# A change to a kernel

A Trainium2 kernel in Tile. Each change is traced through the code before it is run; then its result is given, and at the end why.

## The inputs

From the reference program:

~~~python
kernel_name = 'mk_conv_seq_d2_conv_nchw64_a5f704'
~~~

The reference program's inputs, by name, type and shape:

~~~text
x: float32 [8, 64, 64, 64]
L0_conv_wq: float32 [64, 64]
L0_conv_bq: float32 [64]
L0_conv_wk: float32 [64, 64]
L0_conv_bk: float32 [64]
L0_conv_wv: float32 [64, 64]
L0_conv_bv: float32 [64]
L1_conv_move1: float32 [1, 64, 1, 1]
L1_conv_w1: float32 [64, 64, 1, 1]
L1_conv_cb1: float32 [64]
L1_conv_gamma1: float32 [64]
L1_conv_beta1: float32 [64]
L1_conv_rm1: float32 [64]
L1_conv_rv1: float32 [64]
L1_conv_move3: float32 [1, 64, 1, 1]
L1_conv_w3: float32 [64, 64, 3, 3]
L1_conv_cb3: float32 [64]
L1_conv_gamma3: float32 [64]
L1_conv_beta3: float32 [64]
L1_conv_rm3: float32 [64]
L1_conv_rv3: float32 [64]
L1_conv_move5: float32 [1, 64, 1, 1]
L1_conv_w5: float32 [64, 64, 5, 5]
L1_conv_cb5: float32 [64]
L1_conv_gamma5: float32 [64]
L1_conv_beta5: float32 [64]
L1_conv_rm5: float32 [64]
L1_conv_rv5: float32 [64]
L1_conv_gw: float32 [64, 16]
L1_conv_gb: float32 [64]
~~~

## The kernel

This version passes the check below. Parts that the changes do not touch are left out, as marked.

~~~python
from contextlib import ExitStack
import concourse.bass as bass
import concourse.tile as tile
from concourse import mybir
from concourse._compat import with_exitstack
from concourse.masks import make_identity
F32 = mybir.dt.float32
BF16 = mybir.dt.bfloat16
I32 = mybir.dt.int32
AF = mybir.ActivationFunctionType
ALU = mybir.AluOpType
AX = mybir.AxisListType
PSUM = bass.MemoryType.PSUM
P = 128
C = 64
HH = 64
N = HH * HH
KS = (1, 3, 5)
QB = 512
NQ = N // QB
NK = N // P
ROWS = QB // HH
SPLIT = [slice(0, 224), slice(224, QB)]
H = C
BN_EPS = 1e-5
TAPS = [[(r, c) for r in range(k) for c in range(k)] for k in KS]
FIRST = [0, 1, 10, 35]
DRAM_TILES = (5, 11, 17, 23)
# ... lines 29 to 34 stand in the diff
    n_pairs = x.shape[0] * x.shape[1] // P
    xf = x.rearrange("b c h w -> (b c) (h w)")
    of = out.rearrange("b c h w -> (b c) (h w)")
    img = [slice(0, C), slice(C, P)]
    cp = ctx.enter_context(tc.tile_pool(name="const", bufs=1))
    xp = ctx.enter_context(tc.tile_pool(name="xp", bufs=2))
    bp = ctx.enter_context(tc.tile_pool(name="blocks", bufs=10))
    ep = ctx.enter_context(tc.tile_pool(name="ep", bufs=5))
    fp = ctx.enter_context(tc.tile_pool(name="fp", bufs=1))
    sm = ctx.enter_context(tc.tile_pool(name="small", bufs=2))
    dp = ctx.enter_context(tc.tile_pool(name="dram", bufs=2, space=bass.MemoryType.DRAM))
    ps_s = ctx.enter_context(tc.tile_pool(name="ps_s", bufs=2, space=PSUM))
    ps_a = ctx.enter_context(tc.tile_pool(name="ps_a", bufs=1, space=PSUM))
    ps_m = ctx.enter_context(tc.tile_pool(name="ps_m", bufs=2, space=PSUM))
    def m_tile(name):
        return ps_m.tile([P, QB], F32, tag="m", name=name)
    def x_tile(name):
        return xp.tile([P, N], F32, tag="x", name=f"x_{name}")
    def load_x(name, rows, queues=(nc.sync,)):
        xt = x_tile(name)
        for c in range(4):
            cols = bass.ts(c, N // 4)
            queues[c % len(queues)].dma_start(out=xt[:, cols], in_=xf[rows, cols])
        return xt
    wqv_s = cp.tile([P, P + 21], F32, tag="wqv", name="wqv_s")
    wq_s, vec = wqv_s[:, 0:P], wqv_s[:, P:]
    wk_s = cp.tile([P, P], F32, tag="wk", name="wk_s")
    wv_s = cp.tile([P, P], F32, tag="wv", name="wv_s")
    gw_s = cp.tile([P, P], F32, tag="gw", name="gw_s")
    w_all = xp.tile([P, 35 * C], F32, tag="x", name="w_all")
    w_tap = xp.tile([P, FIRST[3], C], F32, tag="v", name="w_tap")
    nc.scalar.dma_start(out=wqv_s, in_=wqv)
    nc.sync.dma_start(out=wk_s, in_=wk)
    xt = load_x("0", slice(0, P), (nc.sync, nc.scalar, nc.sync, nc.sync))
    nc.sync.dma_start(out=wv_s, in_=wv)
    taps = [slice(0, C), slice(C, 10 * C), slice(10 * C, 35 * C)]
    def load_weights():
        nc.vector.memset(w_all[:, 0:1], 0.0)
        for n in (0, 1, 2):
            for h in range(2):
                nc.sync.dma_start(
                    out=w_all[img[h], taps[n]], in_=(w1, w3, w5)[n].rearrange("o i a b -> o (i a b)")
                )
        for h in range(2):
            nc.sync.dma_start(out=w_tap[img[h]], in_=wtap)
        nc.sync.dma_start(out=gw_s, in_=gw)
    move, cb, gamma = vec[:, 0:3], vec[:, 3:6], vec[:, 6:9]
    beta, rm, rv = vec[:, 9:12], vec[:, 12:15], vec[:, 15:18]
    bq_s, bv_s, gb_s = vec[:, 18:19], vec[:, 19:20], vec[:, 20:21]
    ones = cp.tile([P, P], F32, tag="ones", name="ones")
    nc.vector.memset(ones, 1.0)
    ident = cp.tile([P, P], F32, tag="ident", name="ident")
    make_identity(nc, ident)
    wu = cp.tile([P, P], F32, tag="wu", name="wu")
    nc.gpsimd.memset(wu, 0.0)
    rec = cp.tile([P, 8], F32, tag="rec", name="rec")
    fit = cp.tile([P, 2, n_pairs * (NQ + 1) + 1], F32, tag="fit", name="fit")
    lim = cp.tile([P, 3], F32, tag="lim", name="lim")
    nc.vector.memset(lim[:, 0:1], -LOW)
    nc.vector.memset(lim[:, 1:2], HIGH)
    wt = cp.tile([P, FIRST[3], C], BF16, tag="wt", name="wt")
    wc = {
        k: cp.tile([P, k + 3, k * C], BF16, tag=f"wc{k}", name=f"wc{k}") for k in KS[1:]
    }
    pads = [k // 2 for k in KS]
    W3, W5 = HH + 2, HH + 4
    sy = [[]] + [
        [
            cp.tile([P, HH + k - 1, HH + k - 1], BF16, tag=f"s{k}", name=f"s{k}")
        ]
        for k in KS[1:]
    ]
    for t, pad in [(t, pad) for ts, pad in zip(sy, pads) for t in ts]:
        nc.gpsimd.memset(t[:, 0:pad, :], 0.0)
        nc.gpsimd.memset(t[:, HH + pad :, :], 0.0)
        nc.gpsimd.memset(t[:, pad : HH + pad, 0:pad], 0.0)
        nc.gpsimd.memset(t[:, pad : HH + pad, HH + pad :], 0.0)
    mm = cp.tile([P, P], F32, tag="mm", name="mm")
    kb = cp.tile([P, 1], F32, tag="kb", name="kb")
    bv2 = cp.tile([P, 1], F32, tag="bv2", name="bv2")
    ngb = cp.tile([P, 1], F32, tag="ngb", name="ngb")
    inv = cp.tile([P, 3], F32, tag="inv", name="inv")
    def warm(n):
        t = m_tile("warm")
        for _ in range(n):
            nc.tensor.matmul(t[:, 0:P], ones, ones, start=True, stop=True)
    def projection():
        t = m_tile("mm_p")
        nc.tensor.matmul(t[:, 0:P], wq_s, wk_s, start=True, stop=True)
        nc.vector.tensor_copy(mm, t[:, 0:P])
    def key_bias():
        t = m_tile("kb_p")
        nc.tensor.matmul(t[:, 0:1], wk_s, bq_s, start=True, stop=True)
        nc.vector.tensor_copy(kb, t[:, 0:1])
    def vectors():
        nc.vector.tensor_scalar(inv, rv, BN_EPS, None, ALU.add)
        nc.vector.tensor_scalar(bv2, bv_s, 2.0, None, ALU.mult)
        nc.vector.tensor_scalar(ngb, gb_s, -1.0, None, ALU.mult)
        nc.scalar.activation(inv, inv, AF.Sqrt)
        nc.scalar.activation(lim[:, 2:3], ones[:, 0:1], AF.Exp)
    sf = cp.tile([P, 3], F32, tag="sf", name="sf")
    nm = cp.tile([P, 3], F32, tag="nm", name="nm")
    def weight_mean(n):
        one = slice(n, n + 1)
        nc.vector.tensor_reduce(nm[:, one], w_all[:, taps[n]], AX.X, ALU.add, negate=True)
        nc.vector.tensor_scalar(nm[:, one], nm[:, one], 1.0 / (C * KS[n] ** 2), None, ALU.mult)
    def weight_scale(n):
        one = slice(n, n + 1)
        nc.vector.tensor_reduce(
            sf[:, one], w_all[:, taps[n]], AX.X, ALU.add, apply_absolute_value=True
# ... lines 145 to 150 left out
    def norms():
        nc.vector.reciprocal(inv, inv)
# ... lines 153 to 159 left out
        nc.vector.tensor_reduce(shift, sh3, AX.X, ALU.add)
    diag = cp.tile([C, 3, C], F32, tag="diag", name="diag")
    nmb = cp.tile([P, 3, C], F32, tag="nmb", name="nmb")
    def mean_rows():
        for n in range(3):
            nc.vector.tensor_scalar(diag[:, n, :], ident[0:C, 0:C], nm[0:C, n : n + 1], None, ALU.mult)
    def mean_rows_out():
        pm = m_tile("nmb_p")
        nc.tensor.matmul(
            pm[:, 0 : 3 * C], ones[0:C, :], diag.rearrange("p n c -> p (n c)"), start=True, stop=True
        )
        nc.vector.tensor_copy(nmb, pm[:, 0 : 3 * C].rearrange("p (n c) -> p n c", c=C))
    def centre(n):
        ws = w_tap[:, FIRST[n] : FIRST[n + 1], :]
        nc.vector.tensor_tensor(
            ws, ws, nmb[:, n : n + 1, :].broadcast_to([P, len(TAPS[n]), C]), ALU.add
# ... lines 176 to 181 left out
        at = FIRST[k // 2] + k * r
# ... lines 183 to 211 left out
    class Pair:
        def __init__(self, name, xt):
            self.name, self.x = name, xt
            self.dma = nc.sync.dma_start
            self.xs = sm.tile([P, 8], F32, tag="xs", name=f"xs_{name}")
# ... lines 217 to 219 left out
        def tile(self, pool, tag, i, shape=(P, QB), dtype=F32):
            return pool.tile(list(shape), dtype, tag=tag, name=f"{tag}_{self.name}_{i}")
        def mean_part(self, c, cols, scalar=False):
            if scalar:
                junk = sm.tile([P, N // 4], BF16, tag="cl", name=f"mean_{self.name}_{c}")
                nc.scalar.activation(
                    junk[:, 0 : cols.stop - cols.start],
                    self.x[:, cols],
                    AF.Identity,
                    accum_out=self.xs[:, c : c + 1],
                )
            else:
                nc.vector.tensor_reduce(self.xs[:, c : c + 1], self.x[:, cols], AX.X, ALU.add)
        def mean_sum(self, parts=4):
            self.xm = self.tile(sm, "xm", 0, (P, 1))
            nc.vector.tensor_reduce(self.xm, self.xs[:, 0:parts], AX.X, ALU.add)
        def mean_scores(self):
            self.pm = m_tile(f"pm_{self.name}")
            for b in range(2):
                nc.tensor.matmul(
                    self.pm[img[b], 0:1], mm[img[b], img[b]], self.xm[img[b]], start=True, stop=True
                )
        def mean_scores_out(self):
            self.mx = self.tile(sm, "mx", 0, (P, 1))
            nc.vector.tensor_scalar(self.mx, self.pm[:, 0:1], 1.0 / N, None, ALU.mult)
        def minus_mean_scores(self):
            self.nmx = self.tile(sm, "nmx", 0, (P, 1))
            nc.vector.tensor_scalar(self.nmx, self.pm[:, 0:1], -1.0 / N, None, ALU.mult)
        def value_tiles(self):
            self.v = self.tile(xp, "v", 0, (P, NK, P))
            wx = self.wx = self.tile(sm, "wx", 0, (P, C + 2))
            for b in range(2):
                nc.vector.tensor_copy(wx[img[b], 0:C], wv_s[img[b], img[b]])
        def value_weights(self, tiles=True):
            if tiles:
                self.value_tiles()
            else:
                nc.vector.tensor_scalar(
                    self.wx[:, C + 1 : C + 2], self.pm[:, 0:1], -1.0 / (8 * N), None, ALU.mult
                )
            nc.vector.tensor_tensor(self.wx[:, C : C + 1], self.mx, kb, ALU.add)
        def early_queries(self, qb):
            q = self.q[qb] = self.tile(sm, "q", qb)
            nc.vector.tensor_copy(q[img[0]], self.pq[0][img[0]])
            nc.scalar.copy(q[img[1]], self.pq[1][img[1]])
        def early_values(self):
            pv = self.pv = acc_banks(f"pv_{self.name}_e")
            for i in range(4):
                for h in range(2):
                    for b in range(2):
                        nc.tensor.matmul(
                            pv[b][img[h], i * C : (i + 1) * C],
                            self.x[img[b], bass.ds(i * P + h * H, H)],
                            self.wx[img[b], 0:C],
                            start=True,
                            stop=True,
                        )
        def early_values_out(self):
            for b in range(2):
                nc.scalar.copy(
                    self.v[:, 0:4, img[b]], self.pv[b][:, 0 : 4 * C].rearrange("p (t c) -> p t c", c=C)
                )
        def early_columns(self, i0):
            if i0 == 0:
                self.add = self.tile(sm, "add", 0, (P, 2, 4, 2))
            pb = misc_banks(f"pb_{self.name}_e{i0}")
            for i in range(2):
                for h in range(2):
                    for b in range(2):
                        nc.tensor.matmul(
                            pb[b][img[h], 2 * i : 2 * i + 2],
                            self.x[img[b], bass.ds((i0 + i) * P + h * H, H)],
                            self.wx[img[b], C : C + 2],
                            start=True,
                            stop=True,
                        )
            for b in range(2):
                nc.vector.tensor_copy(
                    self.add[:, b, i0 : i0 + 2], pb[b][:, 0:4].rearrange("p (t c) -> p t c", c=2)
                )
        def early_exponentials(self, ps, j):
            e = ep.tile([P, 2, QB], F32, tag="e", name=f"e_{self.name}_e{j}")
            for b in range(2):
                nc.scalar.activation(
                    e[:, b, :], ps[:, b, :], AF.Exp, scale=1.0 / 8.0, bias=self.add[:, b, j, 1:2]
                )
            return e
        def early_unary(self):
            self.eu = self.tile(sm, "eu", 0, (P, 2, NK))
            nc.scalar.activation(self.eu[:, :, 0:4], self.add[:, :, :, 0], AF.Exp)
        def mean_to_queries(self, qb):
# ... lines 311 to 339 stand in the diff
            nc.vector.tensor_tensor(
                tv,
                self.v[:, 4 * g : 4 * g + 4, :].rearrange("p t (b c) -> p b t c", b=2),
                self.eu[:, :, 4 * g : 4 * g + 4].unsqueeze(3).broadcast_to([P, 2, 4, C]),
                ALU.mult,
            )
            if g == 0:
                self.vu = t
            else:
                if g == 1:
                    old, self.vu = self.vu, self.tile(fp, "vu", 0)
                else:
                    old = self.vu
                nc.vector.tensor_tensor(self.vu, old, t, ALU.add)
        def unary_sum(self):
            for w in (2 * P, P):
                nc.vector.tensor_tensor(
                    self.vu[:, 0:w], self.vu[:, 0:w], self.vu[:, w : 2 * w], ALU.add
# ... lines 358 to 373 stand in the diff
        def shifted_unary(self):
            u = self.tile(sm, "u", 0, (P, 1))
            nc.vector.tensor_tensor(u, self.mx, kb, ALU.add)
            for b in range(2):
                nc.vector.tensor_scalar(wu[img[b], img[b]], ones[img[b], 0:C], u[img[b]], None, ALU.mult)
            us = self.tile(sm, "us", 0, (P, NQ))
            ux = self.tile(sm, "ux", 0, (P, NQ))
            um = self.tile(sm, "um", 0, (P, NQ))
            def logits(nb, again):
                pu = m_tile(f"pu_{self.name}_{nb}_{again}")
                nc.tensor.matmul(pu, wu, self.x[:, bass.ts(nb, QB)], start=True, stop=True)
                return pu
            for nb in range(NQ):
                nc.vector.tensor_reduce(um[:, nb : nb + 1], logits(nb, 0), AX.X, ALU.max)
            top = self.tile(sm, "top", 0, (P, 1))
            nc.vector.tensor_reduce(top, um, AX.X, ALU.max, negate=True)
            for nb in range(NQ):
                one = slice(nb, nb + 1)
                eu = self.tile(sm, "cl", f"e{nb}")
                nc.scalar.activation(eu, logits(nb, 1), AF.Exp, bias=top, accum_out=us[:, one])
                nc.vector.scalar_tensor_tensor(
                    eu, eu, 1.0, self.x[:, bass.ts(nb, QB)], ALU.mult, ALU.mult, accum_out=ux[:, one]
                )
            su = self.tile(sm, "su", 1, (P, 1))
            xu = self.tile(sm, "xu", 0, (P, 1))
            nc.vector.tensor_reduce(su, us, AX.X, ALU.add)
            nc.vector.tensor_reduce(xu, ux, AX.X, ALU.add)
            nc.vector.reciprocal(su, su)
            nc.vector.tensor_tensor(xu, xu, su, ALU.mult)
            po = m_tile(f"pw_{self.name}")
            nc.tensor.matmul(po[:, 0:1], wv_s, xu, start=True, stop=True)
            self.ou = self.tile(sm, "ou", 0, (P, 1))
            nc.vector.tensor_tensor(self.ou, po[:, 0:1], bv2, ALU.add)
        def check(self, r, i, sides=(0, 1)):
            w = r.shape[-1]
            for side in sides:
                if w <= 8:
                    junk = self.tile(sm, "ck", f"{i}_{side}", (P, 8), BF16)
                else:
                    junk = self.tile(fp, "rc", f"ck_{i}_{side}", dtype=BF16)
                nc.scalar.activation(
                    junk[:, 0:w],
                    r,
                    AF.Sign,
                    bias=lim[:, side : side + 1],
                    scale=1.0 - 2.0 * side,
                    accum_out=fit[:, side, i : i + 1],
                )
        def query_tiles(self, qb, two=None):
            self.pq = (two or misc_banks)(f"pq_{self.name}_{qb}")
        def queries(self, qb, b):
            nc.tensor.matmul(
                self.pq[b][img[b], :],
                mm[img[b], img[b]],
                self.x[img[b], bass.ts(qb, QB)],
                start=True,
                stop=True,
            )
        def queries_out(self, qb):
            q = self.q[qb] = self.tile(sm, "q", qb)
            nc.vector.tensor_scalar(q[img[0]], self.pq[0][img[0]], self.mx[img[0]], None, ALU.subtract)
            nc.scalar.activation(q[img[1]], self.pq[1][img[1]], AF.Identity, bias=self.nmx[img[1]])
        def copy_x(self, qb, row):
            self.xc = self.tile(fp, "xc", qb, (P, SPLIT[1].stop - SPLIT[1].start))
            for b in range(2):
                c = SPLIT[1 - b]
                nc.sync.dma_start(
                    out=self.xc[img[1 - b], 0 : c.stop - c.start],
                    in_=xf[row + b * C : row + b * C + C, qb * QB + c.start : qb * QB + c.stop],
                )
        def split_queries(self, qb, b, h):
            c = SPLIT[h]
            w = c.stop - c.start
            data = self.x[img[b], bass.ts(qb, QB)][:, c] if h == b else self.xc[img[h], 0:w]
            nc.tensor.matmul(
                self.pq[h][img[b], 0:w], mm[img[h], img[h]], data, start=True, stop=True
            )
        def split_queries_out(self, qb):
            q = self.q[qb] = self.tile(sm, "q", qb)
            data = [self.pq[h][:, 0 : c.stop - c.start] for h, c in enumerate(SPLIT)]
            nc.vector.tensor_scalar(q[:, SPLIT[0]], data[0], self.mx, None, ALU.subtract)
            nc.scalar.activation(q[:, SPLIT[1]], data[1], AF.Identity, bias=self.nmx)
        def scores(self, qb, j, neg=None, part=(slice(0, QB), 1), exp=True):
            cols, n = part
            w = cols.stop - cols.start
            name = f"{self.name}_{qb}_{cols.start}_{j}"
            ps = ps_s.tile([P, 2, QB], F32, tag="s", name=f"ps_{name}")
# ... lines 461 to 472 left out
            if neg is not None:
                for b in range(2):
                    nc.tensor.matmul(ps[:, b, :], ones[img[b], :], neg[img[b], :], start=False, stop=True)
            e = ep.tile([P, 2, QB], F32, tag="e", name=f"e_{name}")[:, :, 0 : n * w]
            nc.scalar.activation(e, ps[:, :, 0 : n * w], AF.Exp, scale=1.0 / 8.0)
            return e
        def weighted(self, qb, j, e, part=(slice(0, QB), 1)):
            cols, n = part
            w = cols.stop - cols.start
            if j == 0:
                self.acc[qb] = acc_banks(f"acc_{self.name}_{qb}_{cols.start}")
            for t in range(n * j, n * j + n):
                at = (t - n * j) * w
                for b in range(2):
                    for h in range(2):
                        nc.tensor.matmul(
# ... lines 489 to 492 left out
                            stop=(t == NK - 1),
                        )
        def summed(self, qb, j, e, dram=False, begin=nc.vector):
# ... lines 496 to 499 left out
            elif j == 1:
                self.es[qb] = self.tile(sm, "es", qb, (P, 2, QB))[:, :, 0 : e.shape[-1]]
# ... lines 502 to 504 left out
        def weighted_out(self, qb, cols=slice(0, QB)):
# ... lines 506 to 508 left out
            nc.scalar.copy(self.o[qb][0][:, cols], acc[0][:, 0:w])
# ... lines 510 to 536 left out
        def fold_last(self, qb):
            t = self.parts[:, 0, :]
            nc.vector.tensor_reduce(
                rec, t.rearrange("p (k i) -> p k i", i=32), AX.X, ALU.add
            )
            nc.vector.reciprocal(rec, rec)
            nc.vector.transpose(out=self.rc, in_=rec.unsqueeze(2).broadcast_to([P, 8, 32]))
        def spread(self, qb):
# ... lines 545 to 547 left out
            for b in range(2):
                nc.sync.dma_start(
                    out=self.r[qb][img[b], :],
                    in_=rows[2 * b : 2 * b + 2, :].rearrange("s c -> (s c)").unsqueeze(0).broadcast_to([C, QB]),
# ... lines 552 to 559 left out
        def sums_wide(self, qb, part=(slice(0, QB), 1), more=None):
            cols, n = part
            w = cols.stop - cols.start
            sums = m_tile(f"su_{self.name}_{qb}_{cols.start}")
# ... lines 564 to 567 left out
            for i, e in enumerate(data):
                for b in range(2):
                    nc.tensor.matmul(
                        sums[img[b], 0:w],
                        ones[:, 0:C],
# ... lines 573 to 577 left out
        def reciprocals_wide(self, qb, cols):
            if cols.start == 0:
                self.r[qb] = self.tile(fp, "r", qb)
            for a in range(cols.start, cols.stop, P):
                c = slice(a, min(a + P, cols.stop))
                sums, at = self.sums_p
                nc.vector.reciprocal(self.r[qb][:, c], sums[:, c.start - at : c.stop - at])
# ... lines 585 to 589 left out
        def finish(self, qb, cols=slice(0, QB)):
            x2 = self.x2[qb][:, cols]
            nc.vector.tensor_tensor(x2, x2, self.r[qb][:, cols], ALU.mult)
            nc.vector.scalar_tensor_tensor(
                x2, x2, self.ou, self.x[:, bass.ts(qb, QB)][:, cols], ALU.add, ALU.add
            )
        def added_out(self, qb, cols):
            acc, w = self.acc.pop(qb), cols.stop - cols.start
            o = self.o[qb][0][:, cols]
            nc.scalar.copy(o, acc[0][:, 0:w])
            nc.vector.tensor_tensor(self.x2[qb][:, cols], o, acc[1][:, 0:w], ALU.add)
        def check_block(self, qb, side):
            self.check(rec, int(self.name) * NQ + qb, (side,))
        def join_blocks(self):
            y = [self.tile(sm, "cl", f"j{p}", (P, 2 * QB), BF16) for p in (P, C)]
            self.joint = y, self.tile(sm, "es", "j", (P, 2 * QB))
            for i in range(2):
                cols = bass.ts(i, QB)
                self.y1[NQ - 2 + i] = [t[:, cols] for t in y]
                self.s[NQ - 2 + i] = self.joint[1][:, cols]
        def signs(self, qb, r0=0, r1=ROWS, copy=None):
            if qb not in self.y1:
                self.y1[qb] = [
                    sm.tile([p, QB], BF16, tag=f"y{p}", bufs=4, name=f"y{p}_{self.name}_{qb}")
# ... lines 614 to 617 left out
            (copy or self.dma)(out=y[1][img[0], cols], in_=y[0][img[1], cols])
# ... lines 619 to 629 left out
        def begin_lines(self):
            t, at, self.lines = self.tile(fp, "vu", "lines", (P, 2 * QB), BF16), 0, []
# ... lines 632 to 637 left out
        def row_sums(self, n, y0, y1):
# ... lines 639 to 645 left out
            with nc.allow_low_precision(reason="sums of 64 signs"):
                nc.vector.tensor_reduce(out[:, :, pad], src[:, :, pad : pad + HH], AX.X, ALU.add)
            for d in range(1, pad + 1):
                if d == 1:
                    old = out[:, :, pad : pad + 1].broadcast_to([P, nr, 2])
# ... lines 651 to 658 left out
        def gate_lines(self):
            n_rows = N // HH - L0
            self.zl = m_tile(f"zl_{self.name}")
# ... lines 662 to 672 left out
        def gate_lines_out(self):
            n_rows = N // HH - L0
            self.gl = self.tile(sm, "mx", "gl", (P, 1))
            z = self.zl[:, 0 : 3 * n_rows].rearrange("p (k r) -> p k r", k=3)
            junk = self.tile(fp, "xc", "gl", (P, 3, n_rows))
            nc.vector.scalar_tensor_tensor(
                junk, z, 1.0, scale.unsqueeze(2).broadcast_to([P, 3, n_rows]), ALU.mult, ALU.mult, accum_out=self.gl
# ... lines 680 to 692 left out
        def combine(self, k, y, d, f, t):
            tt, stt = nc.vector.tensor_tensor, nc.vector.scalar_tensor_tensor
            w = HH + k - 1
            def pairs(rows, r):
# ... lines 697 to 710 left out
            if k == 5:
# ... lines 712 to 715 left out
                def first():
                    tt(f[:, 0], pairs(d, 1), pairs(d4, 3), ALU.subtract)
                    tt(f[:, 1], pairs(d4, 1), pairs(d, 3), ALU.subtract)
                    tt(f[:, 2], pairs(d4, 1), pairs(d4, 3), ALU.subtract)
                def second():
                    stt(f[:, 2], pairs(y, 3), -9.0, f[:, 2], ALU.mult, ALU.add)
                    tt(f[:, 3], pairs(d4, 0), pairs(d4, 4), ALU.add)
                def third():
                    stt(ends(f), pairs(d, 2), -17.0, f[:, 3], ALU.mult, ALU.add)
# ... lines 725 to 732 left out
            def differences():
                tt(d[:, 0:8, :], y[:, 0:8, :], y[:, 2:10, :], ALU.subtract)
                stt(f[:, 0], pairs(y, 1), -4.0, pairs(y, 3), ALU.mult, ALU.add)
                plus_minus(0, one(0, 1), None, one(0, 0))
            def last():
                a = pairs(d, 1)
# ... lines 739 to 742 left out
                stt(ends(f), pairs(d, 0), 4.0, pairs(d, 2), ALU.mult, ALU.subtract)
# ... lines 744 to 750 left out
        def rows3(self, qb):
            y = sy[1][0][:, qb * ROWS : qb * ROWS + 10, :]
            rows = self.tile(fp, "o0", f"d3_{qb}", (P, 14, W3), BF16)
            f = rows[:, 10:14, :].rearrange("p (q f) w -> p q (f w)", q=2).unsqueeze(1)
# ... lines 755 to 790 left out
        def sum_tile(self, qb):
            return bp.tile([P, QB], F32, tag="sb", bufs=9, name=f"sb_{self.name}_{qb}")
        def gap_column(self):
            if self.gap is None:
                self.gap, self.n_gaps = self.tile(sm, "gap", 0, (P, 2 * NQ)), 0
# ... lines 796 to 800 left out
        def hold(self, z, i, n, by, vector=False):
            if self.t is None:
                tile_ = self.tile(fp, "pt", 0, (P, 14, 2 * HH))
                self.t = tile_[:, 0:8, :]
                self.pairs = tile_[:, 8:14, :].rearrange("p (k q) (i w) -> p k q i w", q=2, i=2)
# ... lines 806 to 813 left out
        def sums_of_pairs(self):
            t = self.t.rearrange("p (k s) (q w) -> p k s q w", s=2, w=HH)
            for r, op in enumerate((ALU.add, ALU.subtract)):
                nc.vector.tensor_tensor(
                    self.pairs[:, :, :, r, :], t[:, 0:3, 0], t[:, 0:3, 1], op
                )
        def odd_powers(self):
            for n, by in ((1, 2.0), (2, 0.5)):
                d = self.pairs[:, n, :, 1, :]
# ... lines 823 to 831 left out
        def add_pair(self, qb, n):
            sv = self.s[qb].rearrange("p (q i r) -> p q i r", q=2, i=2)
            x = self.pairs[:, n].rearrange("p q i w -> p q (i w)")
            for i, by in enumerate(((-4.0, -4.0), (1.0, 4.0), (1.0, 0.25))[n]):
                gap = dict(accum_out=self.gap_column()) if n == 2 else {}
# ... lines 837 to 858 left out
        def convs_out(self, rows, z, n):
            r0, nr, _ = rows
# ... lines 861 to 870 left out
            for h in range(len(z[n])):
                gap = dict(accum_out=self.gap_column()) if n == 2 and h == 1 else {}
# ... lines 873 to 906 left out
        def gate_mean(self):
            self.ga, self.gl = self.tile(sm, "ga", 0, (P, 1)), None
            nc.vector.tensor_reduce(self.ga, self.gap[:, 0 : self.n_gaps], AX.X, ALU.add)
# ... lines 910 to 913 left out
        def gate_logits(self):
            self.pg = m_tile(f"pg_{self.name}")
# ... lines 916 to 928 left out
        def gate_out(self):
            self.gt = self.tile(sm, "gt", 0, (P, 1))
            nc.scalar.activation(self.gt, self.pg[:, 0:1], AF.Exp, bias=ngb, scale=-1.0 / N)
            nc.vector.tensor_scalar(self.gt, self.gt, 1.0, None, ALU.add)
            nc.vector.reciprocal(self.gt, self.gt)
# ... lines 934 to 939 left out
    def mix(q, c, one=None, two=None):
        seqs = {}
        for b in range(2):
            own, copy = [], []
            if q is not None:
                own += ["q", None, None, None]
            if c is not None:
                t1, t3, t5 = [[(n, i) for i in range(KS[n] ** 2)] for n in range(3)]
                half0, half1 = (own, copy) if b == 0 else (copy, own)
# ... lines 949 to 953 left out
            seqs[b, b], seqs[b, 1 - b] = own, copy
        if c is not None:
            p, rows = c
            z, name = {}, f"{p.name}_{rows[0]}"
# ... lines 958 to 965 left out
        for at in range(max(len(seq) for seq in seqs.values())):
            for (b, h), seq in sorted(seqs.items(), key=lambda item: (item[0][0] != item[0][1], item[0])):
# ... lines 968 to 974 left out
                if n not in z:
                    z[n] = (one_bank, one, two)[n](f"z{n}_{name}")[0 : max(n, 1)]
# ... lines 977 to 985 left out
    def mix_rows(q, c):
# ... lines 987 to 990 left out
        if c is not None:
            p, (r0, _, y) = c
# ... lines 993 to 1009 left out
        for _, h, b, (n, i, _) in order:
            if n == ("q",):
                q[0].split_queries(q[1], b, h)
            elif n == (1,):
                if left[n] == 2:
                    p.z1 = m_tile(f"z{p.name}_{qb}_1")
                p.conv_tap((r0, ROWS, y), [[p.z1]], b, 0, 0, 0, True, True)
            else:
                if banks5 is None:
                    banks5 = score_banks(f"z{p.name}_{qb}_5")
                if n[0] == 3:
                    if acc is None:
                        acc = acc_banks(f"z{p.name}_{qb}_3")
                    z = acc[n[1] // 4][:, bass.ts(n[1] % 4, 2 * HH)]
                elif n[1] in (4, 5):
                    z = banks5[0][:, bass.ts(n[1] - 4, 2 * HH)]
                elif n[1] < 4:
                    z = banks5[1][:, bass.ts(n[1], 2 * HH)]
                else:
                    if ends is None:
                        ends = m_tile(f"z{p.name}_{qb}_5e")
                    z = ends[:, bass.ts(n[1] - 6, 2 * HH)]
                p.row_product(z, b, *n, i)
            left[n] -= 1
            if left[n] > 0:
                continue
            if n == ("q",):
                q[0].split_queries_out(q[1])
            elif n == (3, 5):
                p.hold(acc[1][:, 0 : 4 * HH], 6, 2, 0, True)
            elif n == (5, 3):
                p.hold(banks5[0][:, 0 : 4 * HH], 4, 2, 2)
            elif n == (3, 3):
                p.hold(acc[0], 0, 4, 0)
        if c is not None:
            p.join(ends[:, 0 : 4 * HH], 6, 2)
            p.join(banks5[1], 0, 4)
    def one_bank(name):
        return [m_tile(name)]
    def banks(pool, tag):
        def two(name):
            t = pool.tile([P, 2, QB], F32, tag=tag, name=name)
            return [t[:, 0, :], t[:, 1, :]]
        return two
    quarters = [slice(c * N // 4, (c + 1) * N // 4) for c in range(4)]
    score_banks = banks(ps_s, "s")
    def score_tiles(name):
        return [ps_s.tile([P, 2, QB], F32, tag="s", name=f"{name}_{h}")[:, 0, :] for h in range(2)]
    def acc_banks(name):
        return [ps_a.tile([P, QB], F32, tag=f"acc{h}", name=f"{name}_{h}") for h in range(2)]
    def misc_banks(name):
        return [m_tile(f"{name}_{h}") for h in range(2)]
    def rows_of(pr):
        return slice(pr * P, (pr + 1) * P)
    def attend(pairs, early):
        pending = None
        n_blocks = n_pairs * NQ
        def block(g):
            return pairs[g // NQ], g % NQ
        def rows(g):
            return pairs[g // NQ], pairs[g // NQ].rows(g % NQ)
        def plan(g):
            at = {}
            def put(i, f, *a):
                at.setdefault(i, []).append((f, a))
            pr, qb = divmod(g, NQ)
            def nx():
                return pairs[pr + 1]
            if g >= 1:
                p, b = block(g - 1)
                put(0, p.weighted_out, b)
                put(0, p.send, b)
                put(0, p.gather, b)
            def both():
                q = block(g + 1) if g + 1 < n_blocks else None
                mix_rows(q, rows(g - 3) if g >= 3 else None)
            if g >= 1:
                put(0, both)
            if qb == 4 and pr + 1 < n_pairs:
                put(1, lambda: nx().mean_scores())
                put(1, lambda: nx().mean_scores_out())
                put(1, lambda: nx().minus_mean_scores())
                put(2, lambda: nx().value_weights())
            if qb == 0 and pr >= 1 or g == 1:
                put(1 if pr else 3, pairs[g // NQ].unary_end)
                put(1 if pr else 3, pairs[g // NQ].unary_out)
            if g == 1:
                put(5, mean_rows_out)
            if g >= 3:
                p3, b3 = block(g - 3)
                put(1, p3.begin_rows, b3)
                put(2, p3.sums_of_pairs)
                put(3, p3.odd_powers)
                put(3, p3.end_products, b3)
                put(4, p3.add_pair, b3, 0)
                put(8, p3.add_pair, b3, 1)
                put(9, p3.add_pair, b3, 2)
            if g >= 1:
                put(5, p.fold_first, b)
                put(6, p.fold, b)
                put(7, p.fold_last, b)
                put(8, p.spread, b)
                put(9, p.check_block, b, 0)
                put(11, p.check_block, b, 1)
                last = g == n_blocks - 1
                put(11 if last else 13, p.added, b)
                put(13 if last else 15, p.finish, b)
                put(15 if last else 16, p.signs_wide, b, 2)
                put(16 if last else 18, p.signs_wide, b, 1)
                put(17 if last else 20, p.signs, b)
            if g + 2 < n_blocks:
                put(2, lambda: block(g + 2)[0].copy_x(block(g + 2)[1], (g + 2) // NQ * P))
            if 2 <= g < n_blocks - 1:
                p2, b2 = block(g - 2)
                for i in range(5):
                    put(18 + i, p2.row_step, b2, 5, i)
                put(22, p2.row_copies, 5)
                for i in range(2):
                    put(23 + i, p2.row_step, b2, 3, i)
                put(24, p2.row_copies, 3)
            if g == n_blocks - 4:
                put(14, p.copy_tile)
            if g == n_blocks - 2:
                put(22, p.begin_lines)
                put(24, p.row_sums, 2, L0 - pads[2], 48)
                put(26, p.row_sums, 1, L0 - pads[1], 48)
            if qb == 2 and pr >= 1:
                put(11, pairs[pr - 1].gate_mean)
                put(13, pairs[pr - 1].gate)
            if qb in (2, 3) and pr >= 1:
                for i in range(NQ // 2):
                    put((15, 12)[qb - 2] + 4 * i, pairs[pr - 1].store, NQ // 2 * (qb - 2) + i, rows_of(pr - 1))
            if g == 0:
                for i in range(NQ):
                    if i > 0:
                        put(4 * i - 1, pairs[0].values, i)
                    put(4 * i + 1, pairs[0].unary_part, i)
                put(31, pairs[0].unary_sum)
                for i, n in enumerate((2, 1, 0)):
                    put(8 + 8 * i, weight_mean, n)
                    put(12 + 8 * i, weight_scale, n)
                put(28, mean_rows)
            if g == 1:
                for i, n in enumerate((2, 1, 0)):
                    put(7 + 3 * i, centre, n)
                    put(8 + 3 * i, weight_signs, n)
                for i, f in enumerate(weight_combinations(5) + weight_combinations(3)):
                    put(17 + 2 * i, f)
            if g == 2:
                put(10, norms)
            if pr + 1 < n_pairs:
                if qb == 2:
                    def begin():
                        pairs[pr + 1] = Pair(str(pr + 1), x_tile(str(pr + 1)))
                    def load(cols):
                        nc.sync.dma_start(out=nx().x[:, cols], in_=xf[rows_of(pr + 1), cols])
                    put(1, begin)
                    for c in range(8):
                        put(9 + 2 * c, load, bass.ts(c, N // 8))
                if qb == 3:
                    for c in range(8):
                        cols = slice(c * QB, (c + 1) * QB)
                        put(14 + 2 * c, lambda c=c, cols=cols: nx().mean_part(c, cols, True))
                    put(30, lambda: nx().mean_sum(8))
                if qb >= 4:
                    for h in range(2):
                        i = 2 * (qb - 4) + h
                        put(14 + 8 * h, lambda i=i: nx().values(i))
                        put(17 + 8 * h, lambda i=i: nx().unary_part(i))
                    if qb == NQ - 1:
                        put(28, lambda: nx().unary_sum())
            if g == n_blocks - 1:
                put(1, pairs[-1].join_blocks)
            return at
        def plan_last():
            at, (first, _) = {}, PARTS
            for i, steps in plan(n_blocks - 1).items():
                at[i * QB // first[0].stop] = steps
            def put(i, f, *a):
                at.setdefault(i, []).append((f, a))
            p, b = pairs[-1], NQ - 1
# ... lines 1191 to 1196 left out
            put(NK, p.weighted_out, b, cols)
            put(NK + 1, p.added, b, cols)
            put(NK + 1, p.sums_wide, b, first)
            put(NK + 1, p.reciprocals_wide, b, cols)
            put(NK + 2, p.finish, b, cols)
            put(NK + 3, lambda: p.check(p.r[b][:, cols], n_blocks - 1))
            put(NK + 4, p.signs_wide, b, 2, 0, r1)
            put(NK + 5, p.signs_wide, b, 1, 0, r1)
            put(NK + 6, p.signs, b, 0, r1)
            return at
        for g in range(n_blocks):
            pr, qb = divmod(g, NQ)
            last = g == n_blocks - 1
            at = plan_last() if last else plan(g)
            p = pairs[pr]
            parts = PARTS if last else ((slice(0, QB), 1),)
            steps = [(part, j) for part in parts for j in range(NK // part[1])]
# ... lines 1214 to 1225 left out
        p, b = pairs[-1], NQ - 1
# ... lines 1227 to 1236 left out
        halves = p.rows(NQ - 3), p.joint_rows(0, ROWS)
        one, three, five, out1, add = p.last_rows(halves, z1, z3, z5)
# ... lines 1239 to 1248 left out
        for side in range(2):
            p.check(p.r[b][:, cols], n_pairs * (NQ + 1), (side,))
# ... lines 1251 to 1255 left out
        nb_ = sm.tile([P, 1], F32, tag="nb", name="nb")
        nc.vector.tensor_reduce(nb_, fit, AX.XY, ALU.add)
        nc.vector.tensor_scalar(nb_, nb_, n_pairs * (16.0 * NQ + 2.0) - 16.0 + 2 * QB, None, ALU.is_equal)
# ... lines 1259 to 1273 left out
        pb = m_tile("pb")
        nc.tensor.matmul(pb[:, 0:1], ones, nb_, start=True, stop=True)
        run(five[6:])
        add(1, 1)
        good = sm.tile([P, 1], I32, tag="good", name="good")
        nc.vector.tensor_copy(good, pb[:, 0:1])
        p.gate_out()
        by = sm.tile([P, 1], F32, tag="nb", name="by")
        nc.vector.tensor_tensor(by, scale[:, 2:3], p.gt, ALU.mult)
        for i in range(NQ - 3):
            p.store(i, rows_p, parts=2 if i == 0 else 1)
        for h in range(2):
            add(2, h)
            p.store(NQ - 3 + h, rows_p)
        w = QB // 2
        _, z3 = (ps_s.tile([P, 2, QB], F32, tag="s", name=f"z{p.name}_{n}") for n in ("none", "7_3"))
        z1, z5 = m_tile(f"z{p.name}_7_1"), acc_banks(f"z{p.name}_7_5")
# ... lines 1291 to 1293 left out
        _, three, five, _, add = p.last_rows(halves, None, [z3[:, h, 0:w] for h in range(2)], [z[:, 0:w] for z in z5])
        run(three)
        run(five)
        s = p.s[NQ - 1]
# ... lines 1298 to 1300 left out
        nc.vector.scalar_tensor_tensor(s, s, p.gt, p.x2[NQ - 1], ALU.mult, ALU.add)
# ... lines 1302 to 1341 left out
    with tc.If(n_good < P):
        neg = fp.tile([P, QB], F32, tag="t5", name="neg")
        nc.vector.memset(neg, 0.0)
        with tc.For_i(0, n_pairs * P, P) as row:
# ... lines 1346 to 1356 left out
            for g in range(NQ):
                p.values(g, unary=False)
            for qb in range(NQ):
                mix((p, qb), None)
                for h in range(QB // P):
                    part = sm.tile([P, 2, NQ], F32, tag="part", name=f"part_{qb}_{h}")
                    for kb_ in range(NQ):
                        ps = ps_s.tile([P, 2, QB], F32, tag="s", name=f"px_{qb}_{h}_{kb_}")
# ... lines 1365 to 1372 left out
                        nc.vector.tensor_reduce(part[:, :, kb_], ps, AX.X, ALU.max)
                    nm = sm.tile([P, 2], F32, tag="nmx", name=f"nmx_{qb}_{h}")
                    nc.vector.tensor_reduce(nm, part, AX.X, ALU.max, negate=True)
                    pn = m_tile(f"pn_{qb}_{h}")
                    for b in range(2):
                        nc.tensor.matmul(
                            pn[C * b : C * b + 1, 0:P], nm[:, b : b + 1], ident, start=True, stop=True
# ... lines 1380 to 1383 left out
                for j in range(NK):
# ... lines 1385 to 1393 left out
            for qb in range(NQ):
                for n in (1, 2):
                    p.signs_wide(qb, n)
            for qb in range(NQ):
# ... lines 1398 to 1401 left out
            for qb in range(NQ):
# ... lines 1403 to 1452 left out
~~~

## The check

Each version is built for the chip and then run in the instruction-level simulator with its race detector on. The run must end, and the outputs must be finite and agree with the reference within bounds. A version can fail by a data race, a semaphore race, a deadlock, NaN or inf, wrong values, a read of memory that it has not written, or a refusal by the build. The simulator fills memory that was never written with NaN and refuses most reads of bytes that still belong to an earlier tile. Tile gives a tile its slot at its first write; tiles of one tag take their slots in the order in which the code first writes them, while other ready work may be reordered; a deadlock over slots is found when the kernel is built.

## Change 1, to the kernel above

~~~diff
--- before.py
+++ after.py
@@ -29,6 +29,7 @@
 L0 = 40
 PARTS = ((slice(0, 384), 1), (slice(384, QB), 4))
 LOW, HIGH = 1e-20, 1e20
+W_PO = P + 2
 @with_exitstack
 def conv_seq_kernel(ctx, tc, x, wqv, wk, wv, w1, w3, w5, wtap, gw, out):
     nc = tc.nc
@@ -311,29 +312,25 @@
             q = self.q[qb]
             nc.vector.tensor_scalar(q, q, self.mx, None, ALU.subtract)
         def values(self, g, unary=True):
-            pv = ps_s.tile([P, 2, QB], F32, tag="s", name=f"pv_{self.name}_{g}")
+            pv = misc_banks(f"pv_{self.name}_{g}")
             w = C + 1
             for i in range(4):
                 for h in range(2):
                     for b in range(2):
                         nc.tensor.matmul(
-                            pv[img[h], b, i * w : (i + 1) * w],
+                            pv[b][img[h], i * w : (i + 1) * w],
                             self.x[img[b], bass.ds((4 * g + i) * P + h * H, H)],
                             self.wx[img[b], 0:w],
                             start=True,
                             stop=True,
                         )
-            pvv = pv[:, :, 0 : 4 * w].rearrange("p b (t c) -> p b t c", c=w)
-            nc.scalar.copy(
-                self.v[:, 4 * g : 4 * g + 4, :].rearrange("p t (b c) -> p b t c", b=2),
-                pvv[:, :, :, 0:C],
-            )
-            if unary:
-                if g == 0:
-                    self.eu = self.tile(sm, "eu", 0, (P, 2, NK))
-                nc.scalar.activation(
-                    self.eu[:, :, 4 * g : 4 * g + 4], pvv[:, :, :, C], AF.Exp
-                )
+            pvv = [t[:, 0 : 4 * w].rearrange("p (t c) -> p t c", c=w) for t in pv]
+            if unary and g == 0:
+                self.eu = self.tile(sm, "eu", 0, (P, 2, NK))
+            for b in range(2):
+                nc.scalar.copy(self.v[:, 4 * g : 4 * g + 4, img[b]], pvv[b][:, :, 0:C])
+                if unary:
+                    nc.scalar.activation(self.eu[:, b, 4 * g : 4 * g + 4], pvv[b][:, :, C], AF.Exp)
         def unary_part(self, g):
             t = self.tile(sm, "cl", g)
             tv = t.rearrange("p (t b c) -> p b t c", b=2, c=C)
@@ -358,16 +355,22 @@
                 )
             nc.vector.tensor_reduce(self.vu[:, P : P + 2], self.eu, AX.X, ALU.add)
         def unary_end(self):
-            self.po = m_tile(f"po_{self.name}")
-            nc.tensor.matmul(self.po[:, 0 : P + 2], ones, self.vu[:, 0 : P + 2], start=True, stop=True)
+            self.po = m_tile(f"po_{self.name}")[:, 0 : 2 * W_PO].rearrange("p (h w) -> p h w", h=2)
+            for h in range(2):
+                for b in range(2):
+                    nc.tensor.matmul(
+                        self.po[img[b], h, :], ones[img[h], 0:C], self.vu[img[h], 0:W_PO], start=True, stop=True
+                    )
         def unary_out(self):
             po = self.po
             su, raw = (self.tile(sm, n, 0, (P, 1)) for n in ("su", "raw"))
             for b in range(2):
-                nc.vector.reciprocal(su[img[b]], po[img[b], P + b : P + b + 1])
+                nc.vector.tensor_reduce(su[img[b]], po[img[b], :, P + b], AX.X, ALU.add)
+            nc.vector.reciprocal(su, su)
             self.check(su, n_pairs * NQ + int(self.name))
+            junk = self.tile(sm, "cl", "o")[:, 0 : 2 * P].rearrange("p (h w) -> p h w", h=2)
             nc.vector.scalar_tensor_tensor(
-                self.tile(sm, "cl", "o")[:, 0:P], po[:, 0:P], 1.0, ident, ALU.mult, ALU.mult, accum_out=raw
+                junk, po[:, :, 0:P], 1.0, ident.unsqueeze(1).broadcast_to([P, 2, P]), ALU.mult, ALU.mult, accum_out=raw
             )
             self.ou = self.tile(sm, "ou", 0, (P, 1))
             nc.vector.scalar_tensor_tensor(self.ou, raw, su, bv2, ALU.mult, ALU.add)
~~~

### Trace

1. The diff, hunk by hunk.
- Hunk 1 adds `W_PO = P + 2` = 130.
- Hunk 2, `values`: `pv` moves from one `ps_s` tile (tag `s`, `[P, 2, QB]`, two banks) to `misc_banks`, two `ps_m` tiles (tag `m`, bufs=2, one bank each). The single copy and the single Exp become one of each per `b`. The `eu` allocation moves ahead of the loop.
- Hunk 3, `unary_end`: `po` becomes a view `[P, 2, 130]` of one `m` tile. One matmul with K=128 becomes four with K=64, indexed by `h` (input rows) and `b` (output partitions).
- Hunk 3, `unary_out`: `su` comes from a `tensor_reduce` over `h` and then one reciprocal. `junk` grows to `[P, 2, 128]`, and `ident` is broadcast over `h`.

2. `values`, the writes. `w` = 65. Trip i=0 writes columns 0:65, i=1 writes 65:130, and i=3 writes 195:260, within the 512 columns of a bank. `pv[b][img[h], ...]` takes its row tile from `b` (operands start at partition 64b) and its column tile from `h`. Do two row tiles meet in one bank? Row tile 0 writes only `pv[0]` and row tile 1 only `pv[1]`, two tiles live together in two different slots. Each bank has one row tile. Every matmul has `start=True, stop=True`, so the clearing of written-bits harms no open sum.

3. `values`, the reads. `pvv[b]` is `[128, 4, 65]`. `pvv[b][:, :, 0:C]` is `[128, 4, 64]` and matches `self.v[:, 4g:4g+4, img[b]]`. `pvv[b][:, :, C]` is `[128, 4]` and matches `self.eu[:, b, 4g:4g+4]`. For g=1 the outputs are `v` tiles 4:8, and for g=7 tiles 28:32, within NK = 32. Columns 0:260 on all 128 partitions are written in step 2 (h=0 and h=1). Both readers are ScalarE, which may read PSUM. At g=0 `eu` is allocated before its first write at b=0. For pair 0, `values` runs only for `i > 0` and `eu` comes from `early_unary`. In the fallback, `unary=False` skips both the allocation and the Exp. Values equal the old ones.

4. Slots of tag `m`. `values` now needs both slots at once. Is another `m` tile held across a call, with its reader issued later on an engine that the call blocks?
- g=0: calls at steps 3, 7, ..., 27. The other printed steps (`copy_x`, `unary_part`, `unary_sum`, `weight_mean`, `weight_scale`, `mean_rows`) allocate no `m` tile.
- qb>=4: calls at steps 14 and 22. `pm` is written at step 1 of qb=4 and last read by `value_weights` at step 2, whichever branch is taken. The `m` tiles in `mix_rows` are written and read inside `both` at step 0.
- `po` and `nmb_p` have their readers put at the same step as their writers.
- `gate` is put at step 13 only for qb=2, when no `values` runs.
- The bodies of `fold_first`, `fold` and `added` are left out. `fold_last` at step 7 reads `self.parts`, which ends that chain before step 14.
- Fallback: the eight calls follow each other, and each pair of tiles is released by its four ScalarE reads.

The printed lines give no cycle over slots. PSUM use stays at 4 + 2 + 2 = 8 banks, since no tag grows.

5. `unary_end`, the four matmuls, all into one `m` tile, which is one 2 KiB bank:
- h=0, b=0: operands on partitions 0:64, output partitions 0:64, columns 0:130.
- h=0, b=1: operands on 0:64, output 64:128, columns 0:130.
- h=1, b=0: operands on 64:128, output 0:64, columns 130:260.
- h=1, b=1: operands on 64:128, output 64:128, columns 130:260.

Shapes are legal: `ones[img[h], 0:C]` is 64×64, `vu[img[h], 0:130]` is 64×130, and the output is 64×130. Operand starts agree at 64h. `vu[:, 0:128]` and `vu[:, P : P + 2]` are written by `unary_sum`. The byte range per partition is 0 to 1040, inside the bank.

6. Do different row tiles write the same bank and quadrants without synchronisation? Matmul (0,0) is row tile 0 and matmul (1,0) is row tile 64. Both write quadrants 0 and 1 of the `po` bank. Likewise (0,1) and (1,1) both write quadrants 2 and 3. Their columns are disjoint. All four sit back to back on the TensorE queue with no semaphore between them. The Trainium skill, "TensorE: Matmul & The Clock Gate", states that matmuls start and end in program order, but that those in distinct row groups run concurrently, a few nanoseconds apart. Program order therefore does not separate them in time. The Trainium skill, "PSUM — Partial Sum Buffer", states that different row tiles cannot access one bank at the same time, that software must synchronise them, and that two such writes into one bank and quadrant raise the collision error at 4 or more fp32 columns. Here there are 130. The old single matmul used the full 128 rows and had no such pair. Elsewhere the printed code puts row tiles that share output quadrants in separate banks (`pq[h]`, `pv[b]`), and `mean_scores` puts its two row tiles on different quadrants. This is a PSUM bank conflict, met first at g=1, step 3, for pair 0.

7. `unary_out`, arithmetic. `po[p, h, c]` is the sum of `vu[k, c]` over the 64 rows of half h. `po[img[b], :, P + b]` is `[64, 2]` with step 130, and its sum over X gives the full 128-row sum, as before. Both halves of `su` are written before `reciprocal(su, su)`. `junk` is 256 of the 512 columns of a `cl` tile. The `scalar_tensor_tensor` has one PSUM input (`po`) and one SBUF input (`ident`, step 0 on the middle dim), both starting at partition 0. `accum_out=raw` adds `po[p, 0, p] + po[p, 1, p]`, the old diagonal value. Every element read was written by one of the four matmuls. On VectorE the reduces, the reciprocal and the multiply are ordered by Tile's data dependencies.

8. Weighing. Shapes, slots and arithmetic close in steps 2 to 5 and 7. The open fault is in step 6: two row tiles write one bank and the same quadrants with nothing but queue order between them. It arises on every schedule at the first `unary_end`. The build has legal operands and no visible slot cycle, so it should succeed. The forecast is a data race, a PSUM bank conflict between matmuls (0,b) and (1,b) in `po`.

Verdict before the run: it fails with a data race (chance of passing: 17 in 100).

### Result

The version failed with a data race.

~~~text
PsumBankConflict: PSUM bank conflict (core 0): PE WRITE(po_0_919) and the earlier PE WRITE(po_0_919) both use PSUM bank 6, partitions 0-31, and nothing orders them: the earlier instruction is PE instruction #456 and engine PE is only synchronized with PE instructions through #443. PSUM collision: two Tensor Engine matmuls from different row tiles (stationary operands at SBUF partitions 0 and 64, tiling mode 64x64) write the same PSUM bank quadrant (partitions 0-63 and 0-63) without ordering. The PE array runs different row tiles of one tiling mode concurrently; on trn2 this is NRT error 1004 (PSUM_COLLISION) at 4 or more fp32 columns per matmul and silently wrong sums at 1-2 columns.
Prior Instruction I-920 :  PE Matmult wait:S[DVE_49]>=88 out=[dt.float32@po_0_919_set:[[512, 64], [1, 130]]] in=[dt.float32@vu_0_0_364_set:[[512, 64], [1, 130]], dt.float32@ones_98_set:[[128, 64], [1, 64]]] start_tensor_calc=True stop_tensor_calc=True tile_size=(64, 64) tile_position=(0, 0) 
Current Instruction I-922 :  PE Matmult out=[dt.float32@po_0_919_set+130:[[512, 64], [1, 130]]] in=[dt.float32@vu_0_0_364_set+32768:[[512, 64], [1, 130]], dt.float32@ones_98_set+8192:[[128, 64], [1, 64]]] start_tensor_calc=True stop_tensor_calc=True tile_size=(64, 64) tile_position=(64, 0) 
~~~

## Trying a fix

Step 6 already found it. The message's I-920 at tile position (0, 0) is matmul h=0, b=0, and I-922 at (64, 0), output offset 130, is h=1, b=0; both write bank 6, partitions 0-63. A repair must give each `h` its own `m` tile, drained before its slot is reused.

~~~diff
--- before.py
+++ after.py
@@ -356,21 +356,23 @@
             nc.vector.tensor_reduce(self.vu[:, P : P + 2], self.eu, AX.X, ALU.add)
         def unary_end(self):
-            self.po = m_tile(f"po_{self.name}")[:, 0 : 2 * W_PO].rearrange("p (h w) -> p h w", h=2)
+            self.po = self.tile(sm, "raw", 0, (P, 2, 2))
             for h in range(2):
+                po = m_tile(f"po_{self.name}_{h}")
                 for b in range(2):
                     nc.tensor.matmul(
-                        self.po[img[b], h, :], ones[img[h], 0:C], self.vu[img[h], 0:W_PO], start=True, stop=True
+                        po[img[b], 0:W_PO], ones[img[h], 0:C], self.vu[img[h], 0:W_PO], start=True, stop=True
                     )
+                for b in range(2):
+                    nc.vector.tensor_copy(self.po[img[b], 0, h : h + 1], po[img[b], P + b : P + b + 1])
+                junk = self.tile(sm, "cl", f"o{h}")[:, 0:P]
+                nc.vector.scalar_tensor_tensor(
+                    junk, po[:, 0:P], 1.0, ident, ALU.mult, ALU.mult, accum_out=self.po[:, 1, h : h + 1]
+                )
         def unary_out(self):
-            po = self.po
-            su, raw = (self.tile(sm, n, 0, (P, 1)) for n in ("su", "raw"))
-            for b in range(2):
-                nc.vector.tensor_reduce(su[img[b]], po[img[b], :, P + b], AX.X, ALU.add)
+            both = self.tile(sm, "su", 0, (P, 2))
+            nc.vector.tensor_reduce(both, self.po, AX.X, ALU.add)
+            su, raw = both[:, 0:1], both[:, 1:2]
             nc.vector.reciprocal(su, su)
             self.check(su, n_pairs * NQ + int(self.name))
-            junk = self.tile(sm, "cl", "o")[:, 0 : 2 * P].rearrange("p (h w) -> p h w", h=2)
-            nc.vector.scalar_tensor_tensor(
-                junk, po[:, :, 0:P], 1.0, ident.unsqueeze(1).broadcast_to([P, 2, P]), ALU.mult, ALU.mult, accum_out=raw
-            )
             self.ou = self.tile(sm, "ou", 0, (P, 1))
             nc.vector.scalar_tensor_tensor(self.ou, raw, su, bv2, ALU.mult, ALU.add)
~~~

Each `po` bank now holds one row tile. If the second half reuses the first half's slot, it waits for the VectorE reads, which waited for the matmuls. One free `m` slot suffices, so a tile held by `mix_rows` closes no cycle. The sums are the same. The small `raw` and `su` tiles grow by at most 16 bytes of contents together per slot. The remaining risk is a fault in the `values` change that the collision hid. Chance of passing: 84 in 100.

The patched version passed the check.

The pass confirms the cure: each `h` has its own `m` tile, and a reused slot waits for its reads. It was not run on a chip. "must give each `h` its own `m` tile" is too strong: one tile with a wait between the halves would do. Given up is the single multiply over both halves; with one free slot the halves do not overlap. No printed place repeats the slip.

## Why change 1 failed

The Trainium skill, "PSUM — Partial Sum Buffer", decides it: different row tiles of one tiling mode must not write one bank quadrant unsynchronised, even on disjoint columns. The original single matmul used all 128 rows, so it had one row tile. The two `b` writes are column tiles on disjoint partitions, which are allowed. A chip would be harmed too: the page reports error 1004 at 4 or more fp32 columns (not run on a chip).

The trace in hindsight. Step 6 decided it, and it holds.

Step 4 has two false statements and one that the printed lines do not bear out. "last read by `value_weights` at step 2, whichever branch is taken": the call uses the default `tiles=True`, which does not read `pm`; the last printed reader is `minus_mean_scores` at step 1. "written and read inside `both` at step 0" is the unsupported one: `p.z1` is written there, but no printed line of `mix_rows` reads it. "released by its four ScalarE reads", said of the fallback, is false: `unary=False` skips the two Exps, so only the two copies read each pair of tiles.

Step 4 also rested on the left-out bodies of `fold_first`, `fold` and `added`, and on a guess that `fold_last` ends that chain. The first result settles the slot doubt for change 1, since that version was built and reached the simulator. The patched version also built; it needs only one free `m` slot at a time for `po`, because each half is read right after its two matmuls. That a slot is free while `mix_rows` holds a tile rested on left-out lines too, and the build bears it out.

To carry over. When a 128-row matmul is split into halves whose operands start at partitions 0 and 64, list bank and output quadrants for each half. Halves that share both can collide even on disjoint columns, unless each row tile has its own PSUM tile or a wait or an explicit drain separates them. The same holds for any two matmuls from different row tiles of one tiling mode.
